# A change to a kernel

A Trainium2 kernel in Tile. Each change is traced through the code before it is run; then its result is given, and at the end why.

## The inputs

From the reference program:

~~~python
kernel_name = 'mk_sandwich_d1_jaxref_r4_e9ebc0'
_drawn_inputs = setup_inputs
def setup_inputs(seed: int=0):
    np.random.seed(seed)
    _w = jnp.asarray
    def _L0_attn_setup():
        import jax, jax.numpy as jnp
        import numpy as np
        B, S, HIDDEN = (2, 512, 1024)
        TP = 2
        PART = HIDDEN // TP
        NUM_HEADS = 16 // TP
        HEAD_DIM = PART // NUM_HEADS
        MASKED_BIAS = -10000.0
        key = jax.random.key(seed)
        k_x, k_wq, k_bq, k_wo, k_bo = jax.random.split(key, 5)
        x = jax.random.normal(k_x, (B, S, HIDDEN), dtype=jnp.float32)
        w_qkv = jax.random.normal(k_wq, (3 * PART, HIDDEN), dtype=jnp.float32) * 0.02
        b_qkv = jax.random.normal(k_bq, (3 * PART,), dtype=jnp.float32) * 0.02
        w_o = jax.random.normal(k_wo, (HIDDEN, PART), dtype=jnp.float32) * 0.02
        b_o = jax.random.normal(k_bo, (HIDDEN,), dtype=jnp.float32) * 0.02
        return {'x': x, 'w_qkv': w_qkv, 'b_qkv': b_qkv, 'w_o': w_o, 'b_o': b_o}
    _L0_attn_in = _L0_attn_setup()
    def _L0_ffn_setup():
        import jax, jax.numpy as jnp
        import numpy as np
        RANKS = (8, 16, 32, 64)
        TOPK = 1
        SCALING = 1.0 / 4
        key = jax.random.key(seed)
        ks = jax.random.split(key, 7)
        D_IN, D_OUT, MAX_R, N_RANKS = (1024, 1024, 64, len(RANKS))
        B_, S_ = (4, 512)
        return {'hidden_states': jax.random.normal(ks[0], (B_, S_, D_IN), jnp.float32), 'W': jax.random.normal(ks[1], (D_OUT, D_IN), jnp.float32) * 0.02, 'b': jax.random.normal(ks[2], (D_OUT,), jnp.float32) * 0.02, 'A': jax.random.normal(ks[3], (MAX_R, D_IN), jnp.float32) * 0.02, 'B': jnp.zeros((D_OUT, MAX_R), jnp.float32) + jax.random.normal(ks[4], (D_OUT, MAX_R), jnp.float32) * 0.02, 'gate_w': jax.random.normal(ks[5], (N_RANKS, D_IN), jnp.float32) * 0.02, 'gate_b': jax.random.normal(ks[6], (N_RANKS,), jnp.float32) * 0.02}
    _L0_ffn_in = _L0_ffn_setup()
    _d = {'L0_attn_x': _L0_attn_in['x'], 'L0_attn_w_qkv': _L0_attn_in['w_qkv'], 'L0_attn_b_qkv': _L0_attn_in['b_qkv'], 'L0_attn_w_o': _L0_attn_in['w_o'], 'L0_attn_b_o': _L0_attn_in['b_o'], 'L0_ffn_W': _L0_ffn_in['W'], 'L0_ffn_b': _L0_ffn_in['b'], 'L0_ffn_A': _L0_ffn_in['A'], 'L0_ffn_B': _L0_ffn_in['B'], 'L0_ffn_gate_w': _L0_ffn_in['gate_w'], 'L0_ffn_gate_b': _L0_ffn_in['gate_b']}
    _x0 = _d['L0_attn_x']
    _d['L0_attn_x'] = jax.random.normal(jax.random.fold_in(jax.random.key(seed), 1), (8, 512, 1024), dtype=_x0.dtype)
    del _x0
    return _d
def setup_inputs(seed=0):
    import zlib
    import numpy as np
    out = dict(_drawn_inputs(seed))
    spreads = {}
    factors = {'L0_ffn_b': 3.238, 'L0_ffn_gate_b': 22.242}
    for name, (base, spread) in spreads.items():
        noise = np.random.default_rng([zlib.crc32(name.encode()), seed]).standard_normal(out[name].shape)
        drawn = base * np.exp(spread * noise) if base else spread * noise
        out[name] = jnp.asarray(drawn.astype(out[name].dtype))
    for name, factor in factors.items():
        out[name] = (out[name] * factor).astype(out[name].dtype)
    return out
~~~

## The kernel

This version passes the check below.

~~~python
import heapq
from contextlib import ExitStack
import concourse.bass as bass
import concourse.tile as tile
from concourse import mybir, bass_isa
from concourse._compat import with_exitstack
F32 = mybir.dt.float32
F16 = mybir.dt.float16
BF16 = mybir.dt.bfloat16
I32 = mybir.dt.int32
AF = mybir.ActivationFunctionType
ALU = mybir.AluOpType
AX = mybir.AxisListType
PSUM = bass.MemoryType.PSUM
DRAM = bass.MemoryType.DRAM
EPS = 1e-5
BIG = 1e30
TINY = 2.0 ** -20
ONE = 2.0 ** 14
MASKED = -10000.0
LOW = 9800.0
PASSES = ((0, 0), (0, 1), (1, 0))
class Order:
    def __init__(self):
        self.now = 0.0
        self.heap = []
        self.n = 0
    def at(self, t, fn):
        self.n += 1
        heapq.heappush(self.heap, (t, self.n, fn))
    def after(self, d, fn):
        self.at(self.now + d, fn)
    def pump(self):
        while self.heap and self.heap[0][0] <= self.now:
            heapq.heappop(self.heap)[2]()
    def skip(self):
        t, _, fn = heapq.heappop(self.heap)
        self.now = max(self.now, t)
        fn()
    def drain(self):
        while self.heap:
            self.skip()
    def until(self, ready):
        while not ready():
            self.skip()
    def run(self, gen):
        self.pump()
        for _ in gen:
            self.pump()
@with_exitstack
def kernel_body(
    ctx: ExitStack,
    tc: tile.TileContext,
    x: bass.AP,
    wqkv: bass.AP,
    bqkv: bass.AP,
    wo: bass.AP,
    bo: bass.AP,
    wf: bass.AP,
    bf: bass.AP,
    ag: bass.AP,
    bl: bass.AP,
    gb: bass.AP,
    jinv: bass.AP,
    rinv: bass.AP,
    out: bass.AP,
):
    nc = tc.nc
    P = 128
    NB, S, D = x.shape
    NT = S // P
    KC = D // P
    NP = 4
    R = 64
    G = 4
    S_STEP, AV_LAG, K_LAG = 22, 72, 18
    F0 = max(1, min(2, NB - 6))
    cp = ctx.enter_context(tc.tile_pool(name="const", bufs=1))
    wp = ctx.enter_context(tc.tile_pool(name="wts", bufs=1))
    fp = ctx.enter_context(tc.tile_pool(name="f4", bufs=1))
    hp = ctx.enter_context(tc.tile_pool(name="half", bufs=1))
    sp = ctx.enter_context(tc.tile_pool(name="small", bufs=4))
    dp = ctx.enter_context(tc.tile_pool(name="dram", bufs=1, space=DRAM))
    pmm = ctx.enter_context(tc.tile_pool(name="pmm", bufs=3, space=PSUM))
    ps2 = ctx.enter_context(tc.tile_pool(name="ps2", bufs=2, space=PSUM))
    pav = ctx.enter_context(tc.tile_pool(name="pav", bufs=1, space=PSUM))
    V, A, G_, PE, SY = nc.vector, nc.scalar, nc.gpsimd, nc.tensor, nc.sync
    uid = [0]
    def T(pool, shape, dt, tag, bufs=None):
        uid[0] += 1
        kw = {} if bufs is None else {"bufs": bufs}
        return pool.tile(shape, dt, tag=tag, name=f"{tag}_{uid[0]}", **kw)
    cols = cp.tile([P, 192], F32, tag="cols", name="cols")
    ncol = [0]
    def C(shape, dt=F32, name=None):
        if len(shape) == 2 and shape[1] <= 12:
            ncol[0] += shape[1]
            assert ncol[0] <= 192
            return cols[:, ncol[0] - shape[1] : ncol[0]]
        return cp.tile(shape, dt, tag=name, name=name)
    def stage(shape, tag="f4"):
        return T(fp, shape, F32, tag, {"f4": 3, "a32": 2, "xr": 2}[tag])
    def small(w, tag):
        return T(sp, [P, w], F32, tag)
    first = len(nc.cur_bb.bb.instructions)
    def in_order(first):
        last = {}
        info = mybir.DependencyInfo(mybir.DependencyClass.NoSync, mybir.DependencyReason.DATA)
        for ins in nc.cur_bb.bb.instructions[first:]:
            if ins.engine in last:
                tc.add_manual_dep(ins, last[ins.engine], info, reason="order of the work")
            last[ins.engine] = ins.name
    o = Order()
    after = o.after
    mask = C([P, S], BF16, "mask")
    G_.memset(mask, 0.0)
    G_.affine_select(
        out=mask[:, S - P :], in_=mask[:, S - P :], pattern=[[-1, P]],
        compare_op=ALU.is_ge, fill=-BIG, base=0, channel_multiplier=1,
    )
    mhalf = C([P, 2])
    G_.memset(mhalf, -0.5)
    bq_raw = C([P, 12])
    bq_abs = C([P, 12])
    def pow2_reduce(m):
        r = C([P, m.shape[1]])
        G_.partition_all_reduce(r, m, P, bass_isa.ReduceOp.max)
        return r
    def pow2(r):
        n = r.shape[1]
        V.tensor_scalar(r, r, TINY, None, ALU.max)
        p, i = C([P, n]), C([P, n])
        V.tensor_scalar(p.bitcast(I32), r.bitcast(I32), 0x7F800000, None, ALU.bitwise_and)
        V.tensor_scalar(i.bitcast(I32), p.bitcast(I32), -1, 254 << 23, ALU.mult, ALU.add)
        return p, i
    def absmax(dst, src):
        V.tensor_reduce(dst, src, AX.X, ALU.max, apply_absolute_value=True)
    def split(dst_hi, dst_lo, src, scale, eng=V):
        A.activation(dst_hi, src, AF.Copy, scale=scale)
        after(8, lambda: low_part(dst_lo, src, scale, dst_hi, eng))
    def low_part(lo, src, scale, hi, eng):
        if eng is G_:
            A.activation(src, src, AF.Copy, scale=scale)
            G_.tensor_tensor(lo, src, hi, ALU.subtract)
        else:
            V.scalar_tensor_tensor(lo, src, scale, hi, ALU.mult, ALU.subtract)
    def times(dst, src, s1, s2=None):
        if s2 is None:
            V.tensor_scalar(dst, src, s1, None, ALU.mult)
        else:
            V.tensor_scalar(dst, src, s1, s2, ALU.mult, ALU.mult)
    def fetch(src, d, fn, tag="f4", shape=(P, D)):
        st = stage(list(shape), tag)
        SY.dma_start(out=st, in_=src)
        after(d, lambda: fn(st))
    w = {}
    def new_weights():
        w["A"] = T(wp, [P, 2, KC, S], F16, "wA")
        w["B"] = T(wp, [P, 2, 4, KC, P], F16, "wB")
    def new_wC():
        w["C"] = T(wp, [P, 2, 4, KC, P], F16, "wC")
    new_weights()
    def new_wO():
        w["O"] = T(wp, [P, 2, NP, D], F16, "wO")
    new_wO()
    bq = C([P, 8])
    esc = C([P, NP])
    nesc = C([P, NP])
    bv = C([P, NP])
    sc_qk = C([P, 8])
    sc_v = C([P, 1])
    m_v = C([P, 4])
    inv = {}
    def load_x(b, t, tag="f4"):
        xt = stage([P, D], tag)
        SY.dma_start(out=xt, in_=x[b, t * P : (t + 1) * P, :])
        return xt
    def load_chunk(c, tag="f4", eng=SY):
        st = stage([P, KC, P], tag)
        eng.dma_start(out=st, in_=wqkv[c])
        return st
    def chunk_max(dst, st, c):
        absmax(dst, st.rearrange("p a b -> p (a b)"))
        V.tensor_tensor(dst, dst, bq_abs[:, c : c + 1], ALU.max)
    def w_qk(c):
        pair, isk = c % 4, c // 4
        wt = w["B"] if pair < 2 else w["C"]
        n = (pair % 2) * 2 + isk
        return wt[:, 0, n], wt[:, 1, n], sc_qk[:, c : c + 1]
    def split_hi(c, st):
        hi, _, scale = w_qk(c)
        A.activation(hi, st, AF.Copy, scale=scale)
    def split_lo(c, st, eng=V):
        hi, lo, scale = w_qk(c)
        low_part(lo, st, scale, hi, eng)
    def split_qk(c, st, eng=V):
        split_hi(c, st)
        after(8, lambda: split_lo(c, st, eng))
    def split_v(j, st):
        js = slice(j * P, (j + 1) * P)
        split(w["A"][:, 0, :, js], w["A"][:, 1, :, js], st, sc_v, G_ if j == 1 else V)
    def scale_qk(pair, r):
        p, i = pow2(r)
        cs = slice(pair, 8, 4)
        times(sc_qk[:, cs], i, 4.0)
        V.scalar_tensor_tensor(bq[:, cs], bq_raw[:, cs], 8.0, i, ALU.mult, ALU.mult)
        ps = slice(pair, pair + 1)
        times(esc[:, ps], p[:, 0:1], p[:, 1:2], 1.0 / 64)
        times(nesc[:, ps], esc[:, ps], -1.0)
    def prep_qk(pair, sts=None, d=24):
        m = C([P, 2])
        if sts is None:
            sts = [load_chunk(c, "xr") for c in (pair, 4 + pair)]
        def reduce():
            r = pow2_reduce(m)
            after(6, lambda: scale(r))
        def scale(r):
            scale_qk(pair, r)
            if pair == 2:
                new_wC()
            split_qk(pair, sts[0])
            after(6, lambda: split_qk(4 + pair, sts[1], G_))
        for j in range(2):
            after(d + 6 * j, lambda j=j: chunk_max(m[:, j : j + 1], sts[j], pair + 4 * j))
        after(d + 12, reduce)
    def prep_v(sts):
        m = C([P, 1])
        V.tensor_reduce(m, m_v, AX.X, ALU.max)
        r = pow2_reduce(m)
        def scale():
            _, i = pow2(r)
            inv["v"] = i
            times(sc_v, i, 4.0)
            times(bv, bq_raw[:, 8:12], i, 8.0)
            for j in range(4):
                after(2 + 5 * j, lambda j=j: split_v(j, sts[j]))
        after(3, scale)
    bo_s = C([P, D], F32, "bo_s")
    eps_a = C([P, 1])
    sc_o = C([P, 1])
    def split_o(d, step):
        for j in range(4):
            after(d + step * j, lambda j=j: fetch(
                wo[j], 36, lambda st: split(
                    w["O"][:, 0, j, :], w["O"][:, 1, j, :], st, sc_o, G_ if j % 2 else V
                )
            ))
    def prep_o():
        m4 = C([P, 4])
        def reduce():
            m = C([P, 1])
            V.tensor_reduce(m, m4, AX.X, ALU.max)
            after(6, lambda: scale(pow2_reduce(m)))
        def scale(r):
            def go():
                _, i = pow2(r)
                times(sc_o, i, 2.0 ** 13)
                sa = C([P, 1])
                times(sa, sc_o, inv["v"], 8.0)
                times(eps_a, sa, sa, EPS)
                after(20, lambda: times(bo_s, bo_s, sa))
            after(6, go)
        for j in range(4):
            after(30 * j, lambda j=j: fetch(wo[j], 36, lambda st: absmax(m4[:, j : j + 1], st)))
        after(136, reduce)
        SY.dma_start(out=bo_s, in_=bo.partition_broadcast(P))
        split_o(150, 30)
    def rstd_of(var, eps, mul, n=1):
        v = small(n, "lnv")
        if isinstance(eps, float):
            G_.tensor_scalar(v, var, eps, None, ALU.add)
        else:
            G_.tensor_tensor(v, var, eps, ALU.add)
        y = small(n, "lny")
        G_.tensor_tensor(y, v, mhalf[:, :n], ALU.pow)
        t = small(n, "lnt")
        G_.tensor_tensor(t, y, y, ALU.mult)
        G_.tensor_tensor(t, t, v, ALU.mult)
        G_.tensor_scalar(t, t, -0.5 * mul, 1.5 * mul, ALU.mult, ALU.add)
        rstd = small(n, "rstd")
        G_.tensor_tensor(rstd, y, t, ALU.mult)
        return rstd
    def bn_half(st6, k, src):
        V.bn_stats(st6[:, k, :], src)
    def bn_mv(st6, mv=None):
        if mv is None:
            mv = small(2, "mv")
        V.bn_aggr(mv, st6)
        return mv
    def new_st6():
        return T(sp, [P, 2, 6], F32, "st6")
    def ln_stats(xt, mv=None):
        st6 = new_st6()
        for k in range(2):
            bn_half(st6, k, xt[:, k * S : (k + 1) * S])
        return bn_mv(st6, mv)
    def normalise(xt, mv, rstd):
        V.tensor_scalar(xt, xt, mv[:, 0:1], rstd, ALU.subtract, ALU.mult)
    def new_hl(xt):
        hl = T(hp, [P, 2, D], F16, "hl", 2)
        A.copy(hl[:, 0, :], xt)
        return hl
    def ln_low(eng, hl, xt):
        eng.tensor_tensor(hl[:, 1, :], xt, hl[:, 0, :], ALU.subtract)
    def ln_T(hl, XT, t):
        for s in range(2):
            SY.dma_start_transpose(out=XT[:, s, :, t * P : (t + 1) * P], in_=hl[:, s, :])
    def ln_chain(xt, XT, t, mul, done):
        def s1():
            mv = ln_stats(xt)
            after(6, lambda: s2(mv))
        def s2(mv):
            rstd = rstd_of(mv[:, 1:2], EPS, mul)
            after(14, lambda: s3(mv, rstd))
        def s3(mv, rstd):
            normalise(xt, mv, rstd)
            after(6, s4)
        def s4():
            hl = new_hl(xt)
            after(8, lambda: s5(hl))
        def s5(hl):
            ln_low(G_, hl, xt)
            after(14, lambda: (ln_T(hl, XT(), t), done()))
        after(24, s1)
    def new_XT():
        return T(hp, [P, 2, KC, S], F16, "XT", 2)
    x1 = [[T(dp, [P, D], F32, f"x1_{b}_{t}") for t in range(NT)] for b in range(NB)]
    nb_all = C([P, NB, NP, NT, 2], F32, "nb_all")
    def mm(ps, lhsT, rhs, start, stop, cost=None):
        PE.matmul(ps, lhsT=lhsT, rhs=rhs, start=start, stop=stop)
        o.now += ps.free_size() / 512 if cost is None else cost
    def mm3(ps, lhs, rhs, n):
        for j, (a, b) in enumerate(PASSES):
            for k in range(n):
                mm(ps, lhs(a, k), rhs(b, k), k == 0 and j == 0, k == n - 1 and j == 2)
                yield
    def v_block(st, t):
        XT = st["XT"]
        ps = T(pmm, [P, S], F32, "mm")
        yield from mm3(
            ps, lambda a, k: XT[:, a, k, t * P : (t + 1) * P], lambda b, k: w["A"][:, b, k, :], KC
        )
        def evac():
            vt = T(hp, [P, 2, S], F16, "v", 6)
            A.copy(vt[:, 0, :], ps)
            after(5, lambda: V.tensor_tensor(vt[:, 1, :], ps, vt[:, 0, :], ALU.subtract))
            after(10, lambda: st["v"].__setitem__(t, vt))
        after(1, evac)
    HALF = (slice(0, 64), slice(64, 128))
    def qk_chunk(st, c):
        pair, isk = c % 4, c // 4
        XT = st["XT"]
        wt = w["B"] if pair < 2 else w["C"]
        n = (pair % 2) * 2 + isk
        ps = T(pmm, [P, S], F32, "mm")
        for ts in (slice(0, S),) if st["n_ln"] else [slice(t * P, (t + 1) * P) for t in range(NT)]:
            yield from mm3(
                ps[:, ts], lambda a, k: wt[:, a, n, k, :], lambda b, k: XT[:, b, k, ts], KC
            )
        bc = bq[:, c : c + 1]
        def high():
            d = T(hp, [P, 2 + isk, S], F16, "k" if isk else "q", 3)
            for h, r in enumerate(HALF):
                A.activation(d[r, h, :], ps[r], AF.Identity, bias=bc[r])
            after(6, lambda: low(d))
        def low(d):
            if isk:
                for h, r in enumerate(HALF):
                    V.tensor_copy(d[HALF[1 - h], h, :], d[r, h, :])
            for h, r in enumerate(HALF):
                dst = d[r, 2, :] if isk else d[HALF[1 - h], h, :]
                V.scalar_tensor_tensor(dst, ps[r], bc[r], d[r, h, :], ALU.add, ALU.subtract)
            st["qk"][c] = d
            if isk:
                for i in range(NT):
                    t = max(o.now + K_LAG, st["s_time"][0] + S_STEP)
                    st["s_time"][0] = t
                    o.at(t, lambda i=i: softmax_block(st, pair, i))
        after(1, high)
    def softmax_block(st, pair, i):
        q, k, full = st["qk"][pair], st["qk"][4 + pair], st["full"]
        n = NT if full else i + 1
        L = n * P
        s = T(ps2, [P, 2, S], F32, "s")
        ts = slice(i * P, (i + 1) * P)
        for h in range(2):
            mm(s[:, h, :L], q[:, h, ts], k[:, h, :L], True, False)
        for h, r in enumerate(HALF):
            mm(s[:, h, :L], q[r, h, ts], k[r, 2, :L], False, True)
        rsum, rr = small(2, "rsum"), small(2, "rr")
        nb = st["nb"][:, pair, i, :]
        pe = []
        def s1():
            rmax = small(2, "rmax")
            for h in range(2):
                e = T(fp, [P, S], F32, "e", 4)
                if full:
                    keep, drop, fill = full
                    c0 = S - P - i * P
                    V.tensor_tensor(e, s[:, h, :], keep[:, c0 : c0 + S], ALU.mult)
                    V.scalar_tensor_tensor(
                        e, drop[:, c0 : c0 + S], fill[:, pair : pair + 1], e, ALU.mult, ALU.add
                    )
                    V.tensor_reduce(rmax[:, h : h + 1], e, AX.X, ALU.max)
                else:
                    V.tensor_tensor_reduce(
                        out=e[:, :L], in0=s[:, h, :L], in1=mask[:, S - L :], scale=1.0,
                        scalar=-3e38, op0=ALU.add, op1=ALU.max, accum_out=rmax[:, h : h + 1],
                    )
                pe.append(e)
            times(nb, rmax, nesc[:, pair : pair + 1])
            after(7, s2)
        def s2():
            for h in range(2):
                A.activation(
                    pe[h][:, :L], pe[h][:, :L], AF.Exp, bias=nb[:, h : h + 1],
                    scale=esc[:, pair : pair + 1], accum_out=rsum[:, h : h + 1],
                )
            after(10, s3)
        def s3():
            V.reciprocal(rr, rsum)
            times(rr, rr, 1024.0)
            after(3, s4)
        def s4():
            hl = T(hp, [P, NT, 2, 2, P], F16, "phl", 2)
            e3 = [e[:, :L].rearrange("p (j f) -> p j f", f=P) for e in pe]
            for h in range(2):
                A.activation(hl[:, :n, h, 0, :], e3[h], AF.Copy, scale=rr[:, h : h + 1])
            after(7, lambda: s5(hl, e3))
        def s5(hl, e3):
            for h in range(2):
                V.scalar_tensor_tensor(
                    hl[:, :n, h, 1, :], e3[h], rr[:, h : h + 1], hl[:, :n, h, 0, :],
                    ALU.mult, ALU.subtract,
                )
            after(6, lambda: s6(hl))
        def s6(hl):
            PT = T(hp, [P, NT, 2, 2, P], F16, "PT", 4)
            SY.dma_start_transpose(
                out=PT[:, :n].rearrange("p j h s t -> p (j h s) t"),
                in_=hl[:, :n].rearrange("p j h s f -> p (j h s f)"),
            )
            st["PT"][pair, i] = PT
        after(5, s1)
        st["todo"].append((pair, i))
        after(AV_LAG, lambda: av_next(st))
    def av_next(st):
        pair, i = st["todo"][0]
        n = NT if st["full"] else i + 1
        if (pair, i) not in st["PT"] or any(j not in st["v"] for j in range(n)):
            after(4, lambda: av_next(st))
            return
        st["todo"].pop(0)
        av_block(st, pair, i, n)
    def av_block(st, pair, i, n):
        if i == 0:
            st["av"] = T(pav, [P, S], F32, "av")
        av, PT = st["av"], st["PT"].pop((pair, i))
        for j in range(n):
            for m, (a, b) in enumerate(PASSES):
                for h, r in enumerate(HALF):
                    c0 = pair * P + h * 64
                    mm(
                        av[r, i * P : (i + 1) * P], st["v"][j][:, a, c0 : c0 + 64],
                        PT[:, j, h, b, :], j == 0 and m == 0, j == n - 1 and m == 2,
                        0.25 if h == 0 else 0.1,
                    )
        if i < NT - 1:
            return
        def s1():
            v32 = T(fp, [P, S], F32, "v32", 1)
            A.activation(v32, av, AF.Identity, bias=bv[:, pair : pair + 1], scale=2.0 ** -10)
            after(5, lambda: s2(v32))
        def s2(v32):
            VT = T(hp, [P, 2, S], F16, "VT", 6)
            V.tensor_copy(VT[:, 0, :], v32)
            after(4, lambda: s3(v32, VT))
        def s3(v32, VT):
            G_.tensor_tensor(VT[:, 1, :], v32, VT[:, 0, :], ALU.subtract)
            after(6, lambda: st["VT"].__setitem__(pair, VT))
        after(2, s1)
    def o_block(st, b, t):
        ts = slice(t * P, (t + 1) * P)
        st6 = new_st6()
        a = []
        def evac(ps, h):
            if h == 0:
                a.append(stage([P, D], "a32"))
            a32 = a[0]
            hs = slice(h * S, (h + 1) * S)
            V.tensor_tensor(a32[:, hs], ps, bo_s[:, hs], ALU.add)
            bn_half(st6, h, a32[:, hs])
            if h == 1:
                mv = bn_mv(st6)
                after(6, lambda: s2(mv))
        def s2(mv):
            rstd = rstd_of(mv[:, 1:2], eps_a, 1.0)
            after(14, lambda: s3(mv, rstd))
        def s3(mv, rstd):
            normalise(a[0], mv, rstd)
            after(6, s4)
        def s4():
            a32 = a[0]
            G_.tensor_tensor(a32, a32, xr, ALU.add)
            after(24, lambda: SY.dma_start(out=x1[b][t], in_=a32))
        for h in range(2):
            ps = T(pmm, [P, S], F32, "mm")
            yield from mm3(
                ps, lambda a, p: st["VT"][p][:, a, ts],
                lambda b_, p: w["O"][:, b_, p, h * S : (h + 1) * S], NP,
            )
            if h == 0:
                xr = load_x(b, t, "xr")
            after(2, lambda ps=ps, h=h: evac(ps, h))
    f = {}
    def load_f_consts():
        f["gb"] = C([P, 2, G], F32, "gb_f")
        for t in range(2):
            SY.dma_start(out=f["gb"][:, t, :], in_=gb.partition_broadcast(P))
        f["jinv"] = C([P, R], F32, "jinv_f")
        SY.dma_start(out=f["jinv"], in_=jinv.partition_broadcast(P))
        f["rinv"] = C([P, G])
        SY.dma_start(out=f["rinv"], in_=rinv.partition_broadcast(P))
    def scales_f():
        m8, mx = C([P, 8]), C([P, 5])
        def max_ag(st):
            for k, sl in enumerate((slice(0, R), slice(R, R + G))):
                V.tensor_reduce(
                    mx[:, 1 + k : 2 + k], st[:, :, sl], AX.XY, ALU.max, apply_absolute_value=True
                )
        for j in range(8):
            after(60 * j, lambda j=j: fetch(
                wf[j], 36, lambda st: absmax(m8[:, j : j + 1], st)
            ))
        after(480, lambda: fetch(ag, 36, max_ag, shape=(P, KC, R + G)))
        after(540, lambda: fetch(bl, 36, lambda st: absmax(mx[:, 3:4], st)))
        after(600, lambda: fetch(bf.partition_broadcast(P), 36, lambda st: absmax(mx[:, 4:5], st)))
        after(650, lambda: V.tensor_reduce(mx[:, 0:1], m8, AX.X, ALU.max))
        def reduce():
            r = pow2_reduce(mx)
            after(8, lambda: scale(r))
        def scale(r):
            p, i = pow2(r)
            sw, u = C([P, 1]), C([P, 1])
            times(sw, i[:, 0:1], 2.0 ** 12)
            times(u, i[:, 1:2], i[:, 3:4], 2.0 ** 13)
            V.tensor_tensor(sw, sw, u, ALU.min)
            times(u, i[:, 4:5], 2.0 ** 23)
            V.tensor_tensor(sw, sw, u, ALU.min)
            for name in ("a", "g", "gi", "b", "bias"):
                f[name] = C([P, 1])
            f["eps"] = C([P, 2])
            f["w"] = sw
            times(f["a"], i[:, 1:2], 2.0 ** 10)
            times(f["g"], i[:, 2:3], 2.0 ** 10)
            times(f["gi"], p[:, 2:3], 2.0 ** -15)
            times(f["b"], p[:, 1:2], sw, 2.0)
            times(f["bias"], sw, 2.0 ** -9)
            sf = C([P, 1])
            times(sf, sw, 32.0)
            for t in range(2):
                times(f["eps"][:, t : t + 1], sf, sf, EPS)
        after(670, reduce)
    def prep_fx():
        AG = C([P, 2, KC, R + G], F16, "AG")
        B1 = C([P, D], F16, "B1")
        B2 = C([P, D], F16, "B2")
        f.update(AG=AG, B1=B1, B2=B2)
        def do_ag(st):
            split(AG[:, 0, :, :R], AG[:, 1, :, :R], st[:, :, :R], f["a"])
            split(AG[:, 0, :, R:], AG[:, 1, :, R:], st[:, :, R:], f["g"])
        def do_b(st):
            A.activation(B1, st, AF.Copy, scale=f["b"])
            G_.memset(B2, 0.0)
            after(8, lambda: V.scalar_tensor_tensor(
                B2[:R], st[:R], f["b"][:R], B1[:R], ALU.mult, ALU.subtract
            ))
        def do_bias(st):
            bh = T(hp, [P, D], F16, "hl", 2)
            A.activation(B2[64:65, :], st[64:65, :], AF.Copy, scale=f["bias"][64:65])
            A.activation(bh[96:97, :], st[96:97, :], AF.Copy, scale=f["bias"][96:97])
            after(10, lambda: V.scalar_tensor_tensor(
                B2[96:97, :], st[96:97, :], f["bias"][96:97], bh[96:97, :],
                ALU.mult, ALU.subtract,
            ))
        def load_bias():
            st = stage([P, D])
            SY.dma_start(out=st[64:65, :], in_=bf)
            SY.dma_start(out=st[96:97, :], in_=bf)
            after(24, lambda: do_bias(st))
        fetch(ag, 36, do_ag, shape=(P, KC, R + G))
        after(40, lambda: fetch(bl, 36, do_b))
        after(80, load_bias)
    A11, A12, A21, A22, S1, S2, S3, S4 = range(8)
    B11, B12, B21, B22, T1, T2, T3, T4 = range(8)
    HC = KC // 2
    Q = S // 2
    wd = [T(dp, [P, 2, HC, S], F16, f"wd_{k}") for k in range(8)]
    def write_w(j, h):
        st, t = stage([P, 4, Q]), stage([P, 4, Q])
        hs = slice(h * Q, (h + 1) * Q)
        for i in range(2):
            SY.dma_start(
                out=st[:, 2 * i : 2 * i + 2],
                in_=wf[i * HC + j].rearrange("p (a c) -> p a c", a=2)[:, :, hs],
            )
        def sums():
            for n, x, y, op in (
                (0, st[:, 1], st[:, 0], ALU.subtract), (1, t[:, 0], st[:, 3], ALU.subtract),
                (2, st[:, 3], st[:, 1], ALU.subtract), (3, st[:, 2], t[:, 1], ALU.add),
            ):
                V.tensor_tensor(t[:, n], x, y, op)
            after(4, lambda: parts(st, 0, lambda: after(6, lambda: parts(t, 4, lambda: None))))
        def parts(src, k0, then):
            hl = T(hp, [P, 2, 4, Q], F16, "hl", 2)
            split(hl[:, 0], hl[:, 1], src, f["w"])
            def write():
                for k in range(4):
                    if k0 + k != B12:
                        SY.dma_start(out=wd[k0 + k][:, :, j, hs], in_=hl[:, :, k])
                then()
            after(18, write)
        after(36, sums)
    f["W"] = {}
    def load_w(tag, *ks):
        wt = T(wp, [P, 2, 2, HC, S], F16, tag)
        for n, k in enumerate(ks):
            SY.dma_start(out=wt[:, n], in_=wd[k])
            f["W"][k] = wt[:, n]
    sx = {}
    pairs = [(b, 2 * i) for b in range(NB) for i in range(2)]
    def new_pair(q):
        sx[q] = dict(XT=T(hp, [P, 2, 4 * KC, P], F16, "XT", 2))
    def x_prep(q):
        b, t = pairs[q]
        N0, N1, S12 = (
            T(hp, [P, D], F32, "PT", 4) if q % 2 and q > 1 else stage([P, D]) for _ in range(3)
        )
        N = (N0, N1)
        lo, hi = slice(0, S), slice(S, D)
        for i in range(2):
            SY.dma_start(out=N[i], in_=x1[b][t + i])
        def transpose(hl, n):
            for s in range(2):
                SY.dma_start_transpose(
                    out=sx[q]["XT"][:, s, n * KC : (n + 1) * KC, :], in_=hl[:, s, :]
                )
        def s1():
            mv = T(sp, [P, 2, 2], F32, "mv2")
            for i in range(2):
                ln_stats(N[i], mv[:, i, :])
            after(6, lambda: s2(mv))
        def s2(mv):
            r = rstd_of(mv[:, :, 1], EPS, 32.0, 2)
            after(14, lambda: s3(mv, r))
        def s3(mv, r):
            for i in range(2):
                normalise(N[i], mv[:, i, :], r[:, i : i + 1])
            after(5, s4)
        def s4():
            hl = [new_hl(N[i]) for i in range(2)]
            V.tensor_tensor(S12[:, lo], N[1][:, lo], N[1][:, hi], ALU.add)
            V.tensor_tensor(S12[:, hi], N[0][:, lo], S12[:, lo], ALU.subtract)
            after(8, lambda: s5(hl))
        def s5(hl):
            ln_low(G_, hl[0], N[0])
            ln_low(V, hl[1], N[1])
            after(12, lambda: s6(hl))
        def s6(hl):
            if q not in sx:
                after(2, lambda: s6(hl))
                return
            for i in (1, 0):
                transpose(hl[i], i)
            V.tensor_tensor(N[0][:, lo], N[0][:, lo], N[1][:, lo], ALU.subtract)
            V.tensor_tensor(N[0][:, hi], N[0][:, hi], S12[:, hi], ALU.add)
            h2 = new_hl(S12)
            after(6, lambda: s7(h2))
        def s7(h2):
            h3 = new_hl(N[0])
            ln_low(G_, h2, S12)
            after(12, lambda: s8(h2, h3))
        def s8(h2, h3):
            transpose(h2, 2)
            ln_low(G_, h3, N[0])
            after(14, lambda: (transpose(h3, 3), sx[q].__setitem__("ready", True)))
        after(30, s1)
    def route(st):
        XT = st["XT"]
        ps = T(pmm, [P, 2, R + G], F32, "mm")
        for t in range(2):
            yield from mm3(
                ps[:, t, :], lambda a, k: XT[:, a, t * KC + k, :], lambda b, k: f["AG"][:, b, k, :],
                KC,
            )
        def s1():
            xa = T(fp, [P, 2, R], F32, "v32", 1)
            g = T(sp, [P, 2, G], F32, "g")
            V.scalar_tensor_tensor(g, ps[:, :, R:], f["gi"], f["gb"], ALU.mult, ALU.add)
            mx = small(2, "gmx")
            V.tensor_reduce(mx, g, AX.X, ALU.max)
            V.tensor_tensor(g, g, mx.unsqueeze(2).to_broadcast([P, 2, G]), ALU.is_ge)
            V.tensor_tensor(g, g, f["rinv"].unsqueeze(1).to_broadcast([P, 2, G]), ALU.mult)
            iv = small(2, "giv")
            V.tensor_reduce(iv, g, AX.X, ALU.max)
            V.tensor_tensor(
                xa, f["jinv"].unsqueeze(1).to_broadcast([P, 2, R]),
                iv.unsqueeze(2).to_broadcast([P, 2, R]), ALU.is_gt,
            )
            V.scalar_tensor_tensor(xa, ps[:, :, :R], 2.0 ** -11, xa, ALU.mult, ALU.mult)
            xh = T(hp, [P, 2, 2, P], F16, "phl", 2)
            G_.memset(xh[:, 1, :, R:], 0.0)
            G_.memset(xh[:, 1, :, 64:65], ONE)
            G_.memset(xh[:, 1, :, 96:97], ONE)
            after(6, lambda: s2(xa, xh))
        def s2(xa, xh):
            for s in range(2):
                A.copy(xh[:, s, :, :R], xa)
            after(4, lambda: s3(xa, xh))
        def s3(xa, xh):
            V.tensor_tensor(xh[:, 0, :, R:], xa, xh[:, 0, :, :R], ALU.subtract)
            after(2, lambda: s4(xh))
        def s4(xh):
            XA = T(hp, [P, 2, 2, P], F16, "k", 3)
            SY.dma_start_transpose(
                out=XA.rearrange("p s t c -> p (s t) c"), in_=xh.rearrange("p s t c -> p (s t c)")
            )
            st["XA"] = XA
        after(2, s1)
    def f_pair(q, others=(None, None)):
        b, t = pairs[q]
        st = sx[q]
        XT = st["XT"]
        last = q == len(pairs) - 1
        yield from route(st)
        st6 = [new_st6() for _ in range(2)]
        y = {}
        def prod(ps, xi, wi, start, stop=True):
            w_ = f["W"][wi]
            for j, (pa, pb) in enumerate(PASSES):
                for k in range(HC):
                    mm(
                        ps, XT[:, pa, xi * HC + k, :], w_[:, pb, k, :],
                        start and j == 0 and k == 0, stop and j == 2 and k == HC - 1,
                    )
                    yield
        def lora(ps, i, h, start=False):
            o.until(lambda: "XA" in st)
            for s, bm in enumerate((f["B1"], f["B2"])):
                mm(ps, st["XA"][:, s, i, :], bm[:, h * S : (h + 1) * S], start and s == 0, s == 1)
                yield
        def bank():
            return T(pmm, [P, S], F32, "mm")
        def tile_(tag):
            return T(hp, [P, S], F32, tag, {"v": 6, "q": 3}[tag])
        def add(dst, x, z):
            V.tensor_tensor(dst, x, z, ALU.add)
        def finish(*rows):
            n = len(rows)
            mv = T(sp, [P, n, 2], F32, f"mvf{n}")
            for j, i in enumerate(rows):
                bn_mv(st6[i], mv[:, j, :])
            after(5, lambda: f1(rows, mv))
        def f1(rows, mv):
            n = len(rows)
            xr = []
            for j, i in enumerate(rows):
                xr.append(stage([P, D], "xr"))
                SY.dma_start(out=xr[j], in_=x1[b][t + i])
            rstd = rstd_of(mv[:, :, 1], f["eps"][:, :n], 1.0, n)
            after(10, lambda: f2(rows, mv, xr, rstd))
        def f2(rows, mv, xr, rstd):
            nmr = small(len(rows), "nmr")
            V.scalar_tensor_tensor(nmr, mv[:, :, 0], -1.0, rstd, ALU.mult, ALU.mult)
            after(2, lambda: f3(rows, xr, nmr, rstd))
        def f3(rows, xr, nmr, rstd):
            for j, i in enumerate(rows):
                for h in range(2):
                    r = y[i, h]
                    A.activation(
                        r, r, AF.Identity, bias=nmr[:, j : j + 1], scale=rstd[:, j : j + 1]
                    )
                    after(4 + 6 * (2 * j + h), lambda i=i, h=h, r=r, x=xr[j]: f4_(i, h, r, x))
        def f4_(i, h, r, xr):
            hs = slice(h * S, (h + 1) * S)
            eng = V if last and h == 0 else G_
            eng.tensor_tensor(r, r, xr[:, hs], ALU.add)
            rows = slice((t + i) * P, (t + i + 1) * P)
            after(10, lambda: SY.dma_start(out=out[b, rows, hs], in_=r))
        def u1(ps):
            y[0, 0] = tile_("v")
            A.copy(y[0, 0], ps)
        def u2(ps):
            y[1, 0] = tile_("v")
            add(y[1, 0], ps, y[0, 0])
        def u4(ps):
            y[0, 1] = tile_("q")
            add(y[0, 1], ps, y[1, 0])
        def u3(ps):
            y[1, 1] = tile_("q")
            add(y[1, 1], ps, y[0, 1])
            add(y[1, 0], ps, y[1, 0])
        def sum_(i, h, ps):
            add(y[i, h], ps, y[i, h])
            bn_half(st6[i], h, y[i, h])
        for xi, wi, then in ((A11, B11, u1), (S2, T2, u2), (S1, T1, u4)):
            ps = bank()
            yield from prod(ps, xi, wi, True)
            after(1, lambda then=then, ps=ps: then(ps))
        p7, l22 = (T(ps2, [P, 2, S], F32, "s")[:, 0, :] for _ in range(2))
        yield from prod(p7, S3, T3, True)
        after(1, lambda: u3(p7))
        if others[0]:
            yield from others[0]()
        c11 = bank()
        yield from prod(c11, A12, B21, True, False)
        yield from lora(c11, 0, 0)
        after(1, lambda: sum_(0, 0, c11))
        yield from lora(l22, 1, 1, True)
        after(1, lambda: sum_(1, 1, l22))
        c12 = bank()
        yield from prod(c12, S4, B22, True, False)
        yield from lora(c12, 0, 1)
        def row0():
            sum_(0, 1, c12)
            if last:
                finish(0)
        after(1, row0)
        if others[1]:
            yield from others[1]()
        c21 = bank()
        if T4 in f["W"]:
            yield from prod(c21, A22, T4, True, False)
        else:
            yield from prod(c21, A22, B21, True, False)
            yield from prod(c21, A22, T2, False, False)
        yield from lora(c21, 1, 0)
        def row1():
            sum_(1, 0, c21)
            finish(*((1,) if last else (0, 1)))
        after(1, row1)
    s_time = [-100.0]
    def new_a(b, full=None):
        return dict(
            XT=new_XT(), v={}, qk={}, PT={}, VT={}, todo=[], s_time=s_time, full=full, n_ln=0,
            nb=nb_all[:, b],
        )
    def count(st):
        st["n_ln"] = st.get("n_ln", 0) + 1
    def ln1(st, b, t):
        ln_chain(load_x(b, t), lambda: st["XT"], t, 2.0, lambda: count(st))
    sa = {}
    sa[0] = new_a(0)
    SY.dma_start(out=bq_raw, in_=bqkv)
    xs = [load_x(0, t) for t in range(2)]
    cq = [load_chunk(0, "a32"), load_chunk(4, "a32")]
    xs += [load_x(0, 2), load_x(0, 3, "xr")]
    vst = T(wp, [P, 4, KC, P], F32, "wC")
    for j, c in enumerate((1, 5)):
        SY.dma_start(out=vst[:, j], in_=wqkv[c])
    XT = sa[0]["XT"]
    rs = [None] * NT
    def stats(t):
        mv = T(sp, [P, 2, 2], F32, "mv2")
        for j in range(2):
            ln_stats(xs[t + j], mv[:, j, :])
        r = rstd_of(mv[:, :, 1], EPS, 2.0, 2)
        rs[t : t + 2] = [(mv[:, j, :], r[:, j : j + 1]) for j in range(2)]
    def norm(t):
        normalise(xs[t], *rs[t])
    stats(0)
    times(bq_abs, bq_raw, -(2.0 ** -10))
    V.scalar_tensor_tensor(bq_abs, bq_raw, 2.0 ** -10, bq_abs, ALU.mult, ALU.max)
    m = C([P, 2])
    for j in range(2):
        chunk_max(m[:, j : j + 1], cq[j], 4 * j)
    r0 = pow2_reduce(m)
    norm(0)
    norm(1)
    hl = [new_hl(xs[t]) for t in range(2)]
    ln_low(G_, hl[0], xs[0])
    ln_T(hl[0], XT, 0)
    stats(2)
    scale_qk(0, r0)
    split_hi(0, cq[0])
    ln_low(V, hl[1], xs[1])
    ln_T(hl[1], XT, 1)
    norm(2)
    norm(3)
    hl = [new_hl(xs[2])]
    A.dma_start(out=vst[:, 2], in_=wqkv[8])
    hl.append(new_hl(xs[3]))
    ln_low(G_, hl[0], xs[2])
    ln_T(hl[0], XT, 2)
    split_lo(0, cq[0], V)
    ln_low(V, hl[1], xs[3])
    ln_T(hl[1], XT, 3)
    split_hi(4, cq[1])
    split_lo(4, cq[1], V)
    SY.dma_start(out=vst[:, 3], in_=wqkv[9])
    vw = [vst[:, 2], vst[:, 3], load_chunk(10, "xr"), load_chunk(11)]
    prep_qk(1, [vst[:, 0], vst[:, 1]], 0)
    for j in range(4):
        after(16 + 5 * j, lambda j=j: chunk_max(m_v[:, j : j + 1], vw[j], 8 + j))
    after(38, lambda: prep_v(vw))
    for n, d in ((2, 90), (3, 156)):
        after(d, lambda n=n: prep_qk(n))
    for b in range(NB):
        st = sa[b]
        o.until(lambda: b == 0 or st["n_ln"] == NT)
        if b + 1 < NB:
            def start(b=b):
                sa[b + 1] = new_a(b + 1)
            after(20, start)
            for t in range(NT):
                after((21 + 100 * t) if b else (60 + 66 * t), lambda b=b, t=t: ln1(sa[b + 1], b + 1, t))
        else:
            after(20, lambda: new_pair(0))
            after(40, lambda: x_prep(0))
        if b == 0:
            after(330, prep_o)
        if b == 1:
            after(255, load_f_consts)
        if b == F0:
            after(60, scales_f)
        if b == F0 + 1:
            after(300, prep_fx)
        if b == F0 + 2:
            for n in range(2 * HC):
                after(60 + 150 * n, lambda n=n: write_w(n // 2, n % 2))
        def qk(*ps):
            for p in ps:
                o.run(qk_chunk(st, p))
        def vv(*ts):
            for t in ts:
                o.run(v_block(st, t))
        def oo(*ts):
            for t in ts:
                if b > 0:
                    pv = sa[b - 1]
                    o.until(lambda: len(pv["VT"]) == NP)
                    o.run(o_block(pv, b - 1, t))
        qk(0, 4)
        if b == 0:
            qk(1, 5)
            vv(0, 1)
        else:
            vv(0, 1)
            qk(1, 5)
        vv(2, 3)
        if b == NB - 1:
            load_w("wA", T2, B11)
            load_w("wB", T1, B21)
        qk(2, 6)
        oo(0, 1)
        if b == NB - 1:
            x_prep(1)
        qk(3, 7)
        if b == NB - 1:
            load_w("wC", T3, B22)
            new_pair(1)
        oo(2, 3)
    pv = sa[NB - 1]
    def rows_low():
        low = C([P, 1])
        V.tensor_reduce(low, nb_all.rearrange("p b c i h -> p (b c i h)"), AX.X, ALU.max)
        lows = pow2_reduce(low)
        flag = C([P, 1]).bitcast(I32)
        V.tensor_scalar(flag, lows, LOW, None, ALU.is_ge)
        after(40, lambda: f.__setitem__(
            "again", nc.values_load(flag[0:1, 0:1], min_val=0, max_val=1)
        ))
    def last_o(*ts):
        o.until(lambda: len(pv["VT"]) == NP)
        for t in ts:
            yield from o_block(pv, NB - 1, t)
    for q in range(len(pairs)):
        o.until(lambda: "ready" in sx[q])
        if q > 0 and q + 1 < len(pairs):
            new_pair(q + 1)
        if q == 2:
            load_w("wO", T4)
        if q == len(pairs) - 3:
            after(20, rows_low)
        if q + 2 < len(pairs):
            after(69, lambda: x_prep(q + 2))
        o.run(f_pair(q, (lambda: last_o(0, 1), lambda: last_o(2, 3)) if q == 1 else (None, None)))
    o.drain()
    in_order(first)
    with tc.If(f["again"] > 0):
        first = len(nc.cur_bb.bb.instructions)
        fill = C([P, NP])
        V.tensor_scalar(fill.bitcast(I32), esc.bitcast(I32), -1, 254 << 23, ALU.mult, ALU.add)
        times(fill, fill, MASKED)
        new_weights()
        new_wC()
        for c in range(8):
            split_qk(c, load_chunk(c))
            o.drain()
        for j in range(4):
            split_v(j, load_chunk(8 + j))
            o.drain()
        new_wO()
        split_o(0, 50)
        o.drain()
        for b in range(NB):
            st = new_a(b)
            for t in range(NT):
                ln1(st, b, t)
                o.drain()
            for t in range(NT):
                o.run(v_block(st, t))
                o.drain()
            keep, drop = stage([P, D], "xr"), stage([P, D], "xr")
            G_.memset(keep, 1.0)
            G_.affine_select(
                out=keep, in_=keep, pattern=[[-1, D]],
                compare_op=ALU.is_ge, fill=0.0, base=S - P, channel_multiplier=1,
            )
            V.tensor_scalar(drop, keep, -1.0, 1.0, ALU.mult, ALU.add)
            st["full"] = (keep, drop, fill)
            for p in range(NP):
                o.run(qk_chunk(st, p))
                o.run(qk_chunk(st, 4 + p))
                o.drain()
            for t in range(NT):
                o.run(o_block(st, b, t))
                o.drain()
        load_w("wA", T2, B11)
        load_w("wB", T1, B21)
        load_w("wC", T3, B22)
        load_w("wO", T4)
        for q in range(len(pairs)):
            new_pair(q)
            x_prep(q)
            o.drain()
            o.run(f_pair(q))
            o.drain()
        in_order(first)
def kernel(
    L0_attn_x, L0_attn_w_qkv, L0_attn_b_qkv, L0_attn_w_o, L0_attn_b_o, L0_ffn_W, L0_ffn_b,
    L0_ffn_A, L0_ffn_B, L0_ffn_gate_w, L0_ffn_gate_b,
):
    import numpy as _np
    import concourse.bacc as _bacc
    import concourse.tile as _tile
    from concourse import mybir as _mybir
    from concourse.bass_utils import run_bass_kernel_spmd as _run
    c = _np.ascontiguousarray
    x = c(L0_attn_x)
    nb, s, d = x.shape
    f32 = x.dtype
    lay = {
        "x": x,
        "wqkv": c(L0_attn_w_qkv.reshape(12, 128, 8, 128).transpose(0, 3, 2, 1)),
        "bqkv": c(L0_attn_b_qkv.reshape(12, 128).transpose(1, 0)),
        "wo": c(L0_attn_w_o.transpose(1, 0).reshape(4, 128, d)),
        "bo": c(L0_attn_b_o.reshape(1, d)),
        "wf": c(L0_ffn_W.transpose(1, 0).reshape(8, 128, d)),
        "bf": c(L0_ffn_b.reshape(1, d)),
        "ag": c(
            _np.concatenate([L0_ffn_A, L0_ffn_gate_w], 0).reshape(68, 8, 128).transpose(2, 1, 0)
        ),
        "bl": c(_np.concatenate([L0_ffn_B.transpose(1, 0)] * 2, 0)),
        "gb": c(L0_ffn_gate_b.reshape(1, 4)),
        "jinv": (1.0 / (_np.arange(64) + 0.5)).astype(f32).reshape(1, 64),
        "rinv": (1.0 / _np.array([8, 16, 32, 64])).astype(f32).reshape(1, 4),
    }
    nc = _bacc.Bacc("TRN2", target_bir_lowering=False, num_devices=1, dynamic_dma_scratch_size=1024)
    arrays, args = {}, []
    for name, a in lay.items():
        arrays[f"in_{name}_dram"] = a
        args.append(
            nc.dram_tensor(
                f"in_{name}_dram", a.shape, _mybir.dt.from_np(a.dtype), kind="ExternalInput"
            ).ap()
        )
    args.append(
        nc.dram_tensor("out_0_dram", (nb, s, d), _mybir.dt.from_np(f32), kind="ExternalOutput").ap()
    )
    with _tile.TileContext(nc) as tc:
        kernel_body(tc, *args)
    r = _run(nc, [arrays], core_ids=[0])
    return r.results[0]["out_0_dram"]
~~~

## The check

Each version is built for the chip and then run in the instruction-level simulator with its race detector on. The run must end, and the outputs must be finite and agree with the reference within bounds. A version can fail by a data race, a semaphore race, a deadlock, NaN or inf, wrong values, a read of memory that it has not written, or a refusal by the build. The simulator fills memory that was never written with NaN and refuses most reads of bytes that still belong to an earlier tile. Tile gives a tile its slot at its first write; tiles of one tag take their slots in the order in which the code first writes them, while other ready work may be reordered; a deadlock over slots is found when the kernel is built. The race detector takes semaphore waits and drains, with what follows from them, as order. Queue order serves between TensorE's matmuls and transposes, except in the row-tile case below; on another engine it does not order a compute instruction's write after an earlier compute instruction's read, whatever the distance. It also counts as data races, when nothing orders them, two engines on one PSUM bank and 32-partition quadrant, reads included; two matmuls from different row tiles of one tiling mode into one bank and quadrant; and two Pool instructions in which different Q7 cores both read or both write the same 16 partitions, the cores being counted from each operand's start partition. A wait on an engine's compute instruction covers its earlier compute instructions. Most reads of SBUF or PSUM bytes last written under another tensor's name are refused, padding included.

## Change 1, to the kernel above

~~~diff
--- before.py
+++ after.py
@@ -749,8 +749,10 @@
             for s, bm in enumerate((f["B1"], f["B2"])):
                 mm(ps, st["XA"][:, s, i, :], bm[:, h * S : (h + 1) * S], start and s == 0, s == 1)
                 yield
-        def bank():
-            return T(pmm, [P, S], F32, "mm")
+        def bank(kind="mm"):
+            if kind == "s":
+                return T(ps2, [P, 2, S], F32, "s")[:, 0, :]
+            return T(pmm, [P, S], F32, "mm") if kind == "mm" else T(pav, [P, S], F32, "av")
         def tile_(tag):
             return T(hp, [P, S], F32, tag, {"v": 6, "q": 3}[tag])
         def add(dst, x, z):
@@ -803,16 +805,15 @@
         def sum_(i, h, ps):
             add(y[i, h], ps, y[i, h])
             bn_half(st6[i], h, y[i, h])
-        for xi, wi, then in ((A11, B11, u1), (S2, T2, u2), (S1, T1, u4)):
-            ps = bank()
+        for xi, wi, then, kind in (
+            (A11, B11, u1, "s"), (S2, T2, u2, "mm"), (S1, T1, u4, "s"), (S3, T3, u3, "mm")
+        ):
+            ps = bank(kind)
             yield from prod(ps, xi, wi, True)
             after(1, lambda then=then, ps=ps: then(ps))
-        p7, l22 = (T(ps2, [P, 2, S], F32, "s")[:, 0, :] for _ in range(2))
-        yield from prod(p7, S3, T3, True)
-        after(1, lambda: u3(p7))
         if others[0]:
             yield from others[0]()
-        c11 = bank()
+        c11, l22 = bank("av"), bank("s")
         yield from prod(c11, A12, B21, True, False)
         yield from lora(c11, 0, 0)
         after(1, lambda: sum_(0, 0, c11))
@@ -828,7 +829,7 @@
         after(1, row0)
         if others[1]:
             yield from others[1]()
-        c21 = bank()
+        c21 = bank("s")
         if T4 in f["W"]:
             yield from prod(c21, A22, T4, True, False)
         else:
~~~

### Trace

**Step 1. The diff, hunk by hunk.**
- Hunk 1: `bank` gains a `kind`. "mm" is still a `[P, S]` F32 tile of `pmm`; "s" is half 0 of a `[P, 2, S]` tile of `ps2`; "av" is a `[P, S]` tile of `pav`.
- Hunk 2: the product loop takes in the fourth product (S3, T3, u3). Kinds run s, mm, s, mm. The paired `p7, l22` allocation goes; `c11` comes from `pav` and `l22` from `ps2`.
- Hunk 3: `c21` comes from `ps2`. `c12` still uses `bank()`, tag "mm".

**Step 2. Space, shapes and names.**
Banks: `pmm` has 3 of 2 KiB, `ps2` has 2 tiles of 4 KiB (4 banks), `pav` has 1. The total is 8, all of PSUM, and the diff keeps it, since tags and shapes repeat existing ones. Half 0 of an "s" tile is 512 fp32, one whole bank, so each matmul output stays in one bank. Evacuations run on ScalarE (`u1`) and VectorE, both of which may read PSUM. `then` for S3 is `u3`, which needs `y[0, 1]` from `u4` and `y[1, 0]` from `u2`; both were queued with `after(1, ...)` behind earlier products, so they come first. The loop binds `then=then, ps=ps`, so no late binding. This part holds.

**Step 3. The "s" tag inside one pair.**
Order of first writes: A11, S1, l22, c21. A11 is read by `u1` about one unit after its 12 matmuls, S1 likewise by `u4`, l22 by `sum_(1, 1, l22)`. Each reader is emitted before the tag's second-next tile, so two slots suffice in steady state. `l22` is created beside `c11` but first written later by `lora(l22, 1, 1, True)`; no other "s" tile of `f_pair` is written between.

Can a `softmax_block` of the last batch fall between them? In q = 0 it can. Such a tile is read by `s1`, queued `after(5, s1)`, and blocks are at least `S_STEP` = 22 apart, against 12 matmuls per product. So at most one softmax tile lands during a 12-unit product, and the other slot serves it. No circular wait comes from this tag.

**Step 4. The "av" tag: who else uses it?**
`pav` has `bufs=1`. The other user is `av_block`:
- `if i == 0: st["av"] = T(pav, [P, S], F32, "av")`
- matmuls into `av[r, i * P : (i + 1) * P]` for each i = 0..3, issued in four separate calls
- `if i < NT - 1: return`, and only then `after(2, s1)` with `A.activation(v32, av, ...)`.

The tile therefore lives from the i = 0 matmuls to the activation after i = 3. Question: can `c11` be first written inside that life? The calls come from `after(AV_LAG, lambda: av_next(st))`, so their place is fixed by the Python clock, and must be computed.

**Step 5. The clock at the end of the last batch (NB = 8, b = 7).**
Let t7 be the end of `qk_chunk(st, 7)`. `high` runs at t7+1, `low` at t7+7, and each softmax block is placed at `max(o.now + K_LAG, st["s_time"][0] + S_STEP)`: t7+25, +47, +69, +91. The earlier pair's last time does not push these: chunk 6 ended at least 96 matmul units earlier (`oo(0, 1)` 48, `qk(3, 7)` 48), so its last block, at about t6+91, is well past.

A block costs n units (four matmuls of n·128 columns), for n = 1..4. The AV calls follow 72 later: about t7+98 (i = 0), +121 (i = 1), +144 (i = 2), +167 (i = 3). Is `PT` ready at +98? The chain 5+7+10+3+7+6 = 38 ends long before 72, so `av_next` does not put it off.

**Step 6. The clock of `f_pair(0)`.**
After t7 comes `oo(2, 3)`: two `o_block` calls, each 2 × 12 matmuls of one unit, 48 in all. The `VT` of batch 6 is complete, so `o.until` does not skip. Softmax i = 0 and 1 add 3, and leftover AV calls of pair 2 may add several units. End: about t7+51 to t7+60.

Then `f_pair(0)`. `x_prep(0)` was started at 40 units into the batch, and its chain is about 140 long, so `"ready"` is present without a skip. `route` is 48 matmuls of 68/512, about 6.4 units. The four products take 48. Softmax i = 2 and 3 add 7, and AV (3, 0) adds about 1. `others[0]` is None for q = 0. So `c11` is first written near t7+113 to t7+123.

**Step 7. Placing the two together.**
AV (3, 0) is emitted near t7+98, during the S1 or S3 product; AV (3, 3) near t7+167. `c11` falls between with a margin of about 15 units on one side and over 40 on the other. No `o.until` stands between the start of `f_pair(0)` and the `c11` product: `lora`, which has one, comes after it.

Emitted TensorE order is thus: AV (3, 0) matmuls into the "av" tile; `prod(c11, A12, B21, True, False)` into a new "av" tile; then AV (3, 2) and (3, 3) into the first tile, and finally the ScalarE read.

**Step 8. Could the scheduler move them round each other?**
`in_order(first)` adds a dependency from each instruction to the previous one of its engine, TensorE included. So AV (3, 3) cannot go before `c11`'s matmuls. The first `c11` matmul needs the only `pav` slot, whose release depends on every accessor of pair 3's tile, AV (3, 3) and `A.activation(v32, av, ...)` included. These wait behind `c11`. The cycle closes: `c11` waits for the release, the release waits for AV (3, 3), AV (3, 3) waits for `c11`. No second slot exists.

Before the change `c11` came from tag "mm", whose tiles are each read out shortly after their own product, so the long-lived AV tile was never in its way.

**Step 9. Remaining places.**
For q ≥ 2 attention is over, and `c11` is read by `sum_(0, 0, c11)` before the next pair's one, so a single slot is enough. In the `If` block `o.drain()` follows each stage, so AV tiles are done before `f_pair`. `c21` in q = 0 lasts 26 units, but the softmax blocks are all emitted by then. In q = 1, `last_o` uses only "mm". No other fault is found.

**Step 10. Weighing.**
The one fault is the slot cycle on tag "av" in pair q = 0, fixed by emission order and therefore present on every schedule. It is a deadlock over slots, which is met when the kernel is built, before any values or races can appear. A drift of a few units in the clock estimate would not move `c11` out of the 70-unit life of the AV tile. The forecast is a deadlock.

Verdict before the run: it deadlocks (chance of passing: 4 in 100).

### Result

The version deadlocked.

~~~text
DeadlockException: Deadlock detected!
Tile av_2001_11459 (needed by I-11461, InstMatmult from kernel.py::330) is waiting for a slot of tag 'av' of pool 'pav' (bufs=1); all of that tag's slots are held by av_1991_11391.
If the tiles on a line above must be live at the same time, raise bufs= for their tag or give some of them another tag.
  line 1082, in kernel: with _tile.TileContext(nc) as tc:
~~~

## Trying a fix

Steps 7 and 8 found this: av_1991_11391 is the last batch's pair 3 tile, av_2001_11459 is `c11` of q = 0, and I-11461 is a matmul wanting the single `pav` slot. A repair must keep that one `c11` off "av".

~~~diff
--- before.py
+++ after.py
@@ -814,5 +814,5 @@
         if others[0]:
             yield from others[0]()
-        c11, l22 = bank("av"), bank("s")
+        c11, l22 = bank("mm" if q == 0 else "av"), bank("s")
         yield from prod(c11, A12, B21, True, False)
         yield from lora(c11, 0, 0)
~~~

At q = 0, `c11` takes one of three "mm" slots after S2 and S3, both read shortly after their products. At q = 1, `last_o` waits for all `VT` before `c11` takes "av", so the attention tile has been read. PSUM stays at 8 banks. The remaining risk is a softmax tile meeting the "s" products of q = 0; two slots and prompt readers make that small. Chance of passing: 90 in 100.

The patched version passed the check.

The run confirms that keeping `c11` of q = 0 off "av" breaks the cycle and that the "s" and "mm" tiles still build; the patched version was not run on a chip. The patch cures the fault; with it that `c11` waits for an "mm" slot, which it did in the original kernel too. It gives up the "av" bank for that one pair, also in the `If` block, where step 9 finds "av" free. No other place needs mending. The "must" of the try is too strict: a `c11` kept on "av" but first written after `A.activation(v32, av, ...)` of pair 3 is emitted would leave no cycle either.

## Why change 1 failed

The rule comes from the message: a tile of a single-slot tag cannot be written until the tag's earlier tile is released. When some of that tile's matmuls stand behind the write in fixed TensorE order, nothing can release it. In the original kernel `c11` always used "mm", and `av_block` was the only user of `pav`, so no product asked for the `pav` slot during its tile's life.

On a chip. The build stops while the instructions are being ordered, so no program exists and nothing reaches a chip.

The trace in hindsight. The trace's forecast of a deadlock was right, and step 8 decided it, resting on the overlap computed in steps 5 to 7.

One number is false: step 6 gives the `x_prep(0)` chain as "about 140 long". Its delays are 30+6+14+5+8+12+6+12+14 = 107; started at 40, it ends near 147 units into the batch, so "ready" is still there without a skip.

Step 9 leaves "av" in q = 1 unclosed: it says only that `last_o` uses "mm". The closing line is `o.until(lambda: len(pv["VT"]) == NP)`, which runs before that pair's `c11`. The pass of the patched version, which keeps "av" for q > 0, agrees with this, and with step 3 on the new "s" allocations.

To carry over. When a product is moved to a single-slot tag that another routine fills over several delayed calls, place the new tile's first write on the emission clock against the other tile's first write and its later accesses. If it comes after that first write, and a later access to the other tile stands behind it in a fixed engine order or needs an instruction that does, the build deadlocks. If only a read on another engine is left, and that read needs nothing behind the new write, the new write just waits for it.
